# A change to a kernel

A Trainium2 kernel in raw Bass. Each change is traced through the code before it is run; then its result is given, and at the end why.

## The inputs

From the reference program:

~~~python
kernel_name = 'mk_vit_tower_cls_d1_tok_img1024_r4_6bd7bc'
~~~

The reference program's inputs, by name, type and shape:

~~~text
x: float32 [8, 5, 128, 128]
cls_tok: float32 [1, 1, 256]
L0_tok_W: float32 [320, 256]
L0_tok_gamma: float32 [256]
L0_attn_w_qkv: float32 [768, 256]
L0_attn_w_out: float32 [256, 256]
L0_attn_b_out: float32 [256]
L0_ffn_gamma: float32 [256]
L0_ffn_beta: float32 [256]
L0_ffn_router_w: float32 [8, 256]
L0_ffn_W1: float32 [8, 256, 1024]
L0_ffn_W2: float32 [8, 1024, 256]
~~~

## The kernel

This version passes the check below. Parts that the changes do not touch are left out, as marked.

~~~python
from contextlib import ExitStack
import concourse.bass as bass
import numpy as np
from concourse import mybir
F32 = mybir.dt.float32
BF16 = mybir.dt.bfloat16
I32 = mybir.dt.int32
ALU = mybir.AluOpType
ACT = mybir.ActivationFunctionType
AX = mybir.AxisListType
P = 128
B, C, IMG = 8, 5, 128
PATCH = 8
GRID = IMG // PATCH
D = 256
NTOK = GRID * GRID + 1
ROWS = B * NTOK
HEADS, HD = 16, 16
E, F = 8, 1024
KC = D // P
FT = 107
# ... lines 22 to 27 stand in the diff
GROUPS, GT = 4, 4
EPS = 1e-5
TEMP = 1.5
SLOTS = (2 * ROWS + E * (P - 1)) // P
QPART = [0, 0, 1, 1, 0, 2]
KPART = [0, 1, 0, 1, 2, 0]
# ... lines 34 to 40 stand in the diff
    0, 1, 2, 19, 36, 53, 70, 78, 95, 223, 263)
T_END = T_RESET + E * 17
def shape_tables():
    inv = (1.0 / 10000.0 ** (np.arange(0, HD, 2, dtype=np.float32) / np.float32(HD))).astype(np.float32)
    pos = np.minimum(np.arange(TT), NTOK - 1).astype(np.float32)
    ang = (inv[:, None] * pos[None, :]).astype(np.float32)
    lane = np.arange(P) % HD
    cos = np.cos(ang)[lane % (HD // 2)].astype(np.float32)
    sign = np.where(lane < HD // 2, -1.0, 1.0).astype(np.float32)
    sin = (np.sin(ang)[lane % (HD // 2)] * sign[:, None]).astype(np.float32)
    eye = np.eye(P, dtype=np.float32)
    tri = np.triu(np.ones((P, P), np.float32), 1)
    tab = np.zeros((P, T_END), np.float32)
    p = np.arange(P)
    tab[:, T_VM] = p != KT - 1
    tab[:, T_DUMMY] = ROWS + p
    tab[:, T_IDHI:T_IDHI + 17] = np.arange(17)
    tab[:, T_IDLO:T_IDLO + 17] = p[:, None]
    valid = np.ones((P, 17), np.float32)
    valid[B:, 16] = 0
    tab[:, T_VALID:T_VALID + 17] = valid
    tab[:, T_INV:T_INV + 17] = (1 - valid) * 8192
    tab[:, T_DESC:T_DESC + E] = E - np.arange(E)
    tab[:, T_J128:T_J128 + 17] = np.arange(17) * P
    tab[:, T_I128:T_I128 + P] = np.arange(P)
    tab[:, T_I40:T_I40 + SLOTS] = np.arange(SLOTS)
    tab[:, T_RESET:T_END] = np.tile(np.arange(17) != 0, E)
    return cos, sin, eye, tri, tab
class Steps:
    def __init__(self, eng, sem, apart=None):
        self.eng, self.sem, self.n, self.turn, self.apart = eng, sem, 0, 0, apart
    def done(self, ins, apart=None):
        ins.then_inc(self.sem, 1)
        self.n += 1
        wait(self.eng, self.sem, self.turn + self.n, apart or self.apart)
    def enter(self, turn, per):
        self.turn, self.start, self.per = turn * per, self.n, per
    def leave(self, turns):
        assert self.n - self.start == self.per, (self.n, self.start, self.per)
        self.n, self.turn = self.start + self.per * turns, 0
def wait(eng, sem, value, apart=None):
    if not isinstance(value, int) or value > 0:
        eng.wait_ge(sem, value)
        if apart is not None and not isinstance(value, int):
            eng.sem_inc(apart, 1)
def vit_block(nc, x, cls_tok, tok_w, tok_gamma, w_qkv, w_out, b_out, f_gamma, f_beta, router_w, w1, w2,
# ... lines 87 to 99 left out
        def add(self, name, shape, dt=F32):
            t = at(name, shape, dt, self.end)
            self.end += size(shape, dt)
            return t
    with ctx:
        keep = Region(base[0])
        h_tok = keep.add("h_tok", [P, 17, D])
# ... lines 107 to 109 left out
        onesb = keep.add("onesb", [P, P], BF16)
        tab = keep.add("tab", [P, T_END])
# ... lines 112 to 128 left out
        lgt = keep.add("lgt", [P, 17, E])
# ... lines 130 to 132 left out
        pt = ph.add("pt", [P, 8, 3 * TT])
        wqkv_t = ph.add("wqkv_t", [P, KC, 3 * D])
        cos = ph.add("cos", [P, TT])
        sin = ph.add("sin", [P, TT])
        st = Region(keep.end)
        oa = st.add("oa", [P, 2, 4, P])
        xn = st.add("xn", [P, 2, D])
        xnt = st.add("xnt", [P, 2, KC, P])
        ut = st.add("ut", [P, 2, D])
# ... lines 142 to 144 left out
        attn_t = ao.add("attn_t", [P, 4, B * TT])
        su = Region(at_start)
        wq_raw = su.add("wq_raw", [P, 6, D])
        wo_in = su.add("wo_in", [P, KC, D])
        wo_raw = su.add("wo_raw", [P, KC, 4, 4, 32])
        r_raw = su.add("r_raw", [E, D])
        tri_f = su.add("tri_f", [P, P])
        wt = su.add("wt", [FT, 3, D])
        xs = su.add("xs", [P, 2, NFEAT])
        xt = su.add("xt", [FT, 2, 3, P])
        zs = su.add("zs", [P, 2, D])
# ... lines 156 to 184 left out
        xg = fx.add("xg", [P, 2, D])
# ... lines 186 to 188 left out
        yb = fx.add("yb", [P, 2, D])
        W_EXPERT = KC * F * 4
# ... lines 191 to 193 left out
        w2_sb = wr.add("w2_sb", [P, E, F // P, D])
        assert wr.end <= nc.sbuf_usable_end and max(fx.end, ro.end) <= w_start
        first = -(-(ao.end - w_start) // W_EXPERT)
        EARLY = range(first, first + 3)
        OVER_AO = range(first)
        BEHIND = range(first + 3, E)
        ov = Region(w_start + (first + 3) * W_EXPERT)
        zt = ov.add("zt", [P, KC, B * TT])
        x_at = ov.end
        qs = ov.add("qs", [P, 2, HEADS, TT], BF16)
        parts = ov.add("parts", [P, 3, 4, TT], BF16)
# ... lines 205 to 216 stand in the diff
        mpt = ov.add("mpt", [KT, 2, 3, 3, 4], BF16)
        mtb = ov.add("mtb", [12, 2, TT], BF16)
        assert ov.end <= nc.sbuf_usable_end
        s_ps = ctx.enter_context(nc.psum_tensor("s_ps", [P, 2 * BANK], F32))
        st_ps = [ctx.enter_context(nc.psum_tensor(f"st_ps{i}", [P, 2 * BANK], F32)) for i in range(2)]
        o_ps = ctx.enter_context(nc.psum_tensor("o_ps", [P, BANK], F32))
        m_ps = ctx.enter_context(nc.psum_tensor("m_ps", [P, BANK], F32))
        bank = [s_ps[:, 0:BANK], s_ps[:, BANK:], st_ps[0][:, 0:BANK], st_ps[0][:, BANK:],
                st_ps[1][:, 0:BANK], st_ps[1][:, BANK:], o_ps[:, :], m_ps[:, :]]
        split_rows = nc.dram_tensor("split_rows", [3, 4, P, TT], BF16).ap()
        xn_rows = nc.dram_tensor("xn_rows", [ROWS, D], F32).ap()
        acc_rows = nc.dram_tensor("acc_rows", [ROWS + P, D], F32).ap()
        def sem(name):
            return ctx.enter_context(nc.semaphore(name))
        sp_passed, pool_passed, dve_passed = sem("sp_passed"), sem("pool_passed"), sem("dve_passed")
        tok_in = sem("tok_in")
        raw_in = sem("raw_in")
        small_in = sem("small_in")
        w_early_in = sem("w_early_in")
        w_late_in = sem("w_late_in")
        pool_step, dve_step, act_step = sem("pool_step"), sem("dve_step"), sem("act_step")
        setup_ready = sem("setup_ready")
# ... lines 239 to 244 stand in the diff
        z_ready, z_turned, zt_written = sem("z_ready"), sem("z_turned"), sem("zt_written")
        zt_done = sem("zt_done")
        proj_ready, rot_in, x_ready, p1_ready, r_ready, p2_ready, rot_done = (
            sem("proj_ready"), sem("rot_in"), sem("x_ready"), sem("p1_ready"), sem("r_ready"),
            sem("p2_ready"), sem("rot_done"))
        split_out, stack_in = sem("split_out"), sem("stack_in")
        zb_ready, v_ready, v_written = sem("zb_ready"), sem("v_ready"), sem("v_written")
# ... lines 252 to 258 stand in the diff
        base_ready, xn_ready, xn_turned, xnt_ready, lg_ready, lg_read = (
            sem("base_ready"), sem("xn_ready"), sem("xn_turned"), sem("xnt_ready"), sem("lg_ready"), sem("lg_read"))
        xn_out, acc_out = [sem("xn_out0"), sem("xn_out1")], sem("acc_out")
        ro_d, ex_ready, mask_ready, rank_ready, oh_ready, wp_ready, wv_ready, list_ready, route_done = (
            sem("ro_d"), sem("ex_ready"), sem("mask_ready"), sem("rank_ready"), sem("oh_ready"),
            sem("wp_ready"), sem("wv_ready"), sem("list_ready"), sem("route_done"))
        xg_in = [sem("xg_in0"), sem("xg_in1")]
        x_turned, xgt_ready, g1_ready, silu_done, t_ready, ht_ready, g2_ready, y_ready, y_added = (
            sem("x_turned"), sem("xgt_ready"), sem("g1_ready"), sem("silu_done"), sem("t_ready"),
            sem("ht_ready"), sem("g2_ready"), sem("y_ready"), sem("y_added"))
        out_done = sem("out_done")
# ... lines 270 to 272 left out
        zt_b = zt[:, :, :].rearrange("p k (b t) -> p k b t", t=TT)
        zt_grid = zt_b[:, :, :, 1:NTOK].rearrange("p k b (h w) -> p k b h w", w=GRID)
        at_b = attn_t[:, :, :].rearrange("p g (b t) -> p g b t", t=TT)
        at_grid = at_b[:, :, :, 1:NTOK].rearrange("p g b (h w) -> p g b h w", w=GRID)
        def has_s_kind(kind, j):
            return kind != "first" if j < LEAD else kind != "last"
        def s_of(b, j):
            return (b, j + LEAD) if j < LEAD else (b + 1, j - LEAD)
        def misc_uses(b, kind):
            uses = []
            if kind != "first":
                uses += [(1, "mt", b, 1), (5, "mt", b, 2), (9, "mt", b, 3)]
# ... lines 285 to 291 stand in the diff
            s, per = {"p": (rot_in, 4), "v": (v_written, 3), "mt": (mt_copied, 4)}[what]
            return s, b * per + n + 1
# ... lines 294 to 308 stand in the diff
                body(t0 + 1, (t0 + 1) % 2)
                t0 += 2
            if t0 < t1:
# ... lines 312 to 317 stand in the diff
            for b in range(B):
                sp.dma_start(xin[b * GRID:(b + 1) * GRID, :, :, :].rearrange("p (c r) w q -> p c (r w q)", c=C),
                             x[b].rearrange("c (h r) w -> h c (r w)", r=PATCH)).then_inc(tok_in, 16)
            sp.dma_start(wt[:, 0, :], tok_w[0:FT, :]).then_inc(tok_in, 16)
            sp.dma_start(wt[:, 1, :], tok_w[FT:2 * FT, :]).then_inc(tok_in, 16)
            sp.wait_ge(init_done, 1)
# ... lines 324 to 328 left out
            def store_split(bb):
                wait(sp, rot_done, 4 * (bb + 1), apart=sp_passed)
                wait(sp, stack_in, 16 * LOADS * bb)
                sp.dma_start(split_rows.rearrange("r c p t -> p r c t"), parts[:, :, :, :]).then_inc(split_out, 16)
            def load_stack(bb, par, cold):
                wait(sp, split_out, 16 * (bb + 1), apart=sp_passed)
                if not cold:
                    wait(sp, st_ready, HEADS * (bb - 1) + 1)
                    wait(sp, s_ready, HEADS * (bb - 1) + 1)
                for dst, c0, pick in ((qs, 0, QPART), (ks, 2, KPART)):
                    src = split_rows[:, c0:c0 + 2, :, :].rearrange("r c (h i) t -> r i (c h) t", i=HD)
                    for r, part in enumerate(pick):
                        sp.dma_start(dst[r * HD:(r + 1) * HD, par, :, :], src[part]).then_inc(stack_in, 16)
            def max_rows(bb, par, g):
                wait(sp, mt_copied, 4 * bb + g + 1)
                for r in range(MROWS):
                    sp.dma_start(qs[SPLIT + r:SPLIT + r + 1, par, 4 * g:4 * g + 4, :],
                                 mtb[4 * r:4 * r + 4, g % 2, :]).then_inc(mrow_in[g], 16)
            def turn(b, par, kind):
                if kind != "first":
                    max_rows(b, par, 1)
                    if kind != "last":
                        load_stack(b + 1, 1 - par, False)
                    max_rows(b, par, 2)
                    max_rows(b, par, 3)
                if kind != "last":
                    max_rows(b + 1, 1 - par, 0)
                if kind in ("first", "loop"):
                    store_split(b + 2)
            store_split(0)
            load_stack(0, 0, True)
            all_turns(sp, turn)
            sp.wait_ge(norm_done, PRE + 4 * B)
# ... lines 362 to 366 left out
            sp.wait_ge(oa_ready, TILES + 1)
# ... lines 368 to 370 left out
            acc_b = acc_rows[0:TILES * P].rearrange("(w b h) d -> b h w d", w=GRID, b=B)
            for b in range(B):
                sp.dma_start(out[b, 1:NTOK, :].rearrange("(h w) d -> h w d", w=GRID), acc_b[b]).then_inc(out_done, 16)
            sp.dma_start(out[:, 0, :], acc_rows[TILES * P:ROWS, :]).then_inc(out_done, 16)
            sp.wait_ge(out_done, 16 * (B + 1))
        @block.gpsimd
        def _(pool):
# ... lines 378 to 390 stand in the diff
                pool.tensor_tensor(out=rs[0:p, t0:t1], in0=rs[0:p, t0:t1], in1=mhalf[0:p, t0:t1],
                                   op=ALU.pow).then_inc(ready, 1)
            for g in range(GROUPS):
                pool.wait_ge(stats1, GT * (g + 1))
                rstd(mv1, rs1, GT * g, GT * (g + 1), P, rstd1)
                if g > 0:
                    pool.wait_ge(stats2, GT * g)
                    rstd(mv2, rs2, GT * (g - 1), GT * g, P, rstd2)
            pool.wait_ge(stats2, GT * GROUPS + 1)
            rstd(mv2, rs2, GT * (GROUPS - 1), GT * GROUPS + 1, P, rstd2)
            def turn_rot(bb, c):
                wait(pool, rot_in, 4 * bb + c + 1)
                s = c
                step.done(pool.tensor_tensor(out=rot2[:, s, :], in0=rot2[:, s, :], in1=sin[:, :], op=ALU.mult))
# ... lines 405 to 417 left out
            def max_parts(bb, g):
                s = g % 2
                wait(pool, s_read, HEADS * bb + 4 * g + 4, apart=pool_passed)
                wait(pool, mt_ready, 4 * bb + g - 1, apart=pool_passed)
                step.done(pool.tensor_scalar(mneg[:, s, :, :], mx[:, s, :, :], -1.0, None, ALU.mult))
# ... lines 423 to 427 left out
            def copy_z(bb):
                wait(pool, v_ready, 3 * bb, apart=pool_passed)
                pool.tensor_copy(zb[:, :, :], zt_b[:, :, bb, :]).then_inc(zb_ready, 1)
            PER_TURN = 4 + 4 * 4
            def turn(b, par, kind):
                if kind != "first":
                    max_parts(b, 2)
                mids = kind in ("first", "loop")
                if mids:
                    turn_rot(b + 2, 0)
                    turn_rot(b + 2, 1)
                    rest1(b + 2, 0)
                if kind != "first":
                    max_parts(b, 3)
                if mids:
                    rest2(b + 2, 0)
                    turn_rot(b + 2, 2)
                    rest1(b + 2, 1)
                if kind != "last":
                    copy_z(b + 1)
                if mids:
                    rest2(b + 2, 1)
                    turn_rot(b + 2, 3)
                    rest1(b + 2, 2)
                if kind != "last":
                    max_parts(b + 1, 0)
                if mids:
                    rest2(b + 2, 2)
                    rest1(b + 2, 3)
                    rest2(b + 2, 3)
                if kind != "last":
                    max_parts(b + 1, 1)
                if kind == "first":
                    pool.tensor_tensor(out=h_tok[:, 0:TILES, :], in0=h_tok[:, 0:TILES, :],
                                       in1=bout[:, :].unsqueeze(1).to_broadcast([P, TILES, D]),
# ... lines 463 to 468 stand in the diff
            rest1(0, 0)
            rest2(0, 0)
            turn_rot(0, 2)
            rest1(0, 1)
            rest2(0, 1)
            turn_rot(0, 3)
            rest1(0, 2)
# ... lines 476 to 489 stand in the diff
                rstd(mv1, rs1, GT * g, t1, P, rstd3)
                if g > 0:
                    pool.wait_ge(stats4, GT * g)
                    rstd(mv2, rs2, GT * (g - 1), GT * g, P, rstd4)
            pool.wait_ge(stats4, TILES + 1)
            rstd(mv2, rs2, GT * (GROUPS - 1), TILES + 1, P, rstd4)
            pool.wait_ge(wp_ready, 1)
            for n in (1, 2):
                pool.tensor_tensor(out=vals[:, :, 3 + n, :], in0=vals[:, :, 2, :],
                                   in1=wpart[:, n, :].unsqueeze(2).to_broadcast([P, 34, SLOTS]),
                                   op=ALU.mult).then_inc(wv_ready, 1)
# ... lines 501 to 504 left out
            def gather(t, par):
                wait(pool, x_turned, t - 1)
                wait(pool, xg_in[par], 8 * (t - par), apart=pool_passed)
# ... lines 508 to 510 left out
            def scatter(t, par):
                wait(pool, y_added, 16 * t, apart=pool_passed)
                step.done(pool.tensor_copy(s_idx[:, par, :], sid[:, bass.ds(t, 1)]))
                wait(pool, y_ready, t + 1, apart=pool_passed)
# ... lines 515 to 521 left out
            with pool.Fori(0, (SLOTS - 4) // 2, 1) as i:
                step.enter(i, 4)
# ... lines 524 to 526 left out
                step.leave((SLOTS - 4) // 2)
# ... lines 528 to 530 left out
        def _(act):
            act.dma_start(eye[:, :], eye_in).then_inc(tok_in, 16)
            act.dma_start(gam_t[:, :], tok_gamma.unsqueeze(0).to_broadcast([P, D])).then_inc(tok_in, 16)
            act.dma_start(h_tok[0:B, 16, :], cls_tok[0].to_broadcast([B, D])).then_inc(tok_in, 16)
# ... lines 535 to 538 left out
            act.dma_start(tab[:, :], tab_in).then_inc(small_in, 16)
            act.dma_start(cos[:, :], cos_in).then_inc(small_in, 16)
            act.dma_start(sin[:, :], sin_in).then_inc(small_in, 16)
            for dst, src in ((bout, b_out), (gam_f, f_gamma), (bet_f, f_beta)):
                act.dma_start(dst[:, :], src.unsqueeze(0).to_broadcast([P, D])).then_inc(small_in, 16)
            def copy_x(w, par):
                wait(act, tok_turned, w - 1)
                act.activation(xs[:, par, :].rearrange("p (r q) -> p r q", q=PATCH), xin[:, :, w, :],
                               ACT.Copy).then_inc(xs_ready, 1)
            def copy_h(w, par):
                wait(act, tok_proj, w + 1)
                act.activation(h_tok[:, w, :], bank[2 + par][:, 0:D], ACT.Copy).then_inc(h_raw, 1)
            def copy_zt(w, par):
                wait(act, z_turned, w + 1)
                src = bank[4 + par][:, 0:D].rearrange("p (k b h) -> p k b h", k=KC, b=B)
                for k in range(KC):
                    last = act.activation(zt_grid[:, k, :, :, w], src[:, k, :, :], ACT.Copy)
# ... lines 556 to 559 left out
            for g in range(GROUPS):
                if g < GROUPS - 1:
                    tile_pairs(act, GT * g, GT * (g + 1), lambda w, par: (copy_h(w, par), copy_x(w + 2, par)))
                else:
                    for w in range(GT * g, GT * (g + 1)):
                        copy_h(w, w % 2)
                        if w + 2 < TILES:
# ... lines 567 to 570 left out
            act.wait_ge(z_turned, TILES + 1)
            src = bank[4][:, 0:KC * B].rearrange("p (k b) -> p k b", k=KC)
            act.activation(zt_b[:, :, :, 0], src, ACT.Copy).then_inc(zt_written, 1)
            def part1(bb, c):
                wait(act, x_ready, 4 * bb + c + 1)
                if c == 0:
                    wait(act, split_out, 16 * bb)
                act.activation(parts[:, 0, c, :], rot1[:, c, :], ACT.Copy).then_inc(p1_ready, 1)
            def part2(bb, c):
                wait(act, r_ready, 4 * bb + c + 1)
                act.activation(parts[:, 1, c, :], rot2[:, c, :], ACT.Copy).then_inc(p2_ready, 1)
# ... lines 582 to 594 stand in the diff
                    if kind != "first":
                        n = HEADS * b + j
                        wait(act, st_ready, n + 1)
                        if j % 4 == 0:
                            wait(act, pv_done, PRE + 4 * b + j // 4 - 1)
                        act.activation(pt[0:KT, j % 8, :], st_ps[j % 2][0:KT, 0:3 * TT], ACT.Exp,
# ... lines 601 to 606 stand in the diff
                        if j in (8, 10, 12, 14):
                            part2(b + 2, (j - 8) // 2)
                    if kind != "last":
                        if j == 12:
                            copy_v(b + 1, 1 - par, 0)
# ... lines 612 to 625 stand in the diff
                wait(act, lg_ready, w - 1)
                act.activation(xnt[:, par, :, 0:p], bank[2 + par][:, 0:KC * p].rearrange("p (k q) -> p k q", k=KC),
                               ACT.Copy).then_inc(xnt_ready, 1)
            tile_pairs(act, 0, TILES, copy_xnt)
            copy_xnt(TILES, 0, B)
            act.wait_ge(base_ready, TILES + 1)
            act.dma_start(acc_rows[0:TILES * P].rearrange("(w p) d -> p w d", p=P), h_tok[:, 0:TILES, :]).then_inc(acc_out, 16)
            act.dma_start(acc_rows[TILES * P:ROWS, :], h_tok[0:B, TILES, :]).then_inc(acc_out, 16)
# ... lines 634 to 636 left out
            def copy_xgt(t, par):
                wait(act, x_turned, t + 1)
                act.activation(xgt[:, par, :, :], bank[4][:, 0:D].rearrange("p (k q) -> p k q", k=KC),
                               ACT.Copy).then_inc(xgt_ready, 1)
# ... lines 641 to 646 left out
            copy_xgt(0, 0)
            tile_pairs(act, 0, SLOTS - 2, lambda t, par: (silu(t, par), copy_xgt(t + 1, 1 - par)))
            silu(SLOTS - 2, 0)
            copy_xgt(SLOTS - 1, 1)
            silu(SLOTS - 1, 1)
# ... lines 652 to 657 stand in the diff
            for o in range(KC):
                dve.tensor_copy(wo_raw[:, o, :, :, 0:HD],
                                wo_in[:, o, :].rearrange("p (g j i) -> p g j i", g=4, j=4)).then_inc(raw_ready, 1)
            dve.wait_ge(tok_in, 16 * TOK_DMAS)
            dve.tensor_copy(eyeb[:, :], eye[:, :]).then_inc(raw_ready, 1)
            n = 0
            for o in range(0, 6, 2):
                n += 1
                dve.wait_ge(setup_ready, n)
                dve.tensor_copy(wqkv_t[:, :, o * P:(o + 2) * P].rearrange("p k (o q) -> p o k q", o=2),
                                bank[6 + n % 2].rearrange("p (o k q) -> p o k q", o=2, k=KC)).then_inc(setup_read, 1)
            for g in range(0, 4, 2):
                n += 1
                dve.wait_ge(setup_ready, n)
# ... lines 672 to 674 left out
            dve.wait_ge(setup_ready, n)
# ... lines 676 to 683 left out
            def stats(w, par, mv, done, p=P):
                step.done(dve.bn_stats(bst[0:p, par, :], h_tok[0:p, w, :]), apart=dve_passed)
                aggregate(w, par, mv, done, p)
            def norm(dst, src, w, mv, rs, p=P):
                return dve.tensor_scalar(dst, src, mv[0:p, w, 0:1], rs[0:p, w:w + 1] if isinstance(w, int)
                                         else rs[0:p, bass.ds(w, 1)], ALU.subtract, ALU.mult)
            def tok_stats(w, par):
                wait(dve, h_raw, w + 1, apart=dve_passed)
                stats(w, par, mv1, stats1)
            def tok_norm(w, par):
                step.done(norm(h_tok[:, w, :], h_tok[:, w, :], w, mv1, rs1))
                step.done(dve.tensor_tensor(out=h_tok[:, w, :], in0=h_tok[:, w, :], in1=gam_t[:, :], op=ALU.mult), apart=dve_passed)
# ... lines 696 to 699 left out
            def loop(g, body, per):
                if g == 0:
                    for w in range(GT):
                        body(w, w % 2)
                    return
                with dve.Fori(0, GT // 2, 1) as i:
                    step.enter(i, 2 * per)
                    for par in range(2):
                        body(2 * i + (GT * g + par), par)
                    step.leave(GT // 2)
            dve.wait_ge(init_done, 3)
            copy_xt(0, 0)
            for g in range(GROUPS + 2):
                if g < GROUPS - 1:
                    loop(g, lambda w, par: (copy_xt(w + 1, 1 - par), tok_stats(w, par)), 2)
                elif g == GROUPS - 1:
                    for w in range(GT * g, GT * (g + 1)):
                        if w + 1 < TILES:
                            copy_xt(w + 1, 1 - w % 2)
                        tok_stats(w, w % 2)
                if 1 <= g <= GROUPS:
                    dve.wait_ge(rstd1, g)
                    loop(g - 1, tok_norm, 4)
                    if g == GROUPS:
                        stats(16, 0, mv2, stats2, B)
                if g >= 2:
                    dve.wait_ge(rstd2, g - 1)
                    loop(g - 2, tok_z, 0)
            wait(dve, z_turned, TILES - 1)
            norm(zs[0:B, 0, :], h_tok[0:B, 16, :], 16, mv2, rs2, B).then_inc(z_ready, 1)
            dve.wait_ge(zt_written, TILES + 1)
# ... lines 731 to 737 stand in the diff
                dve.stream_shuffle(rot2[:, c, :], m_ps[:, 0:TT], ROTATE)
                dve.tensor_tensor(out=rot1[:, c, :], in0=m_ps[:, 0:TT], in1=cos[:, :], op=ALU.mult).then_inc(rot_in, 1)
            def maximum(bb, h):
                wait(dve, s_ready, HEADS * bb + h + 1)
                if h % 4 == 0:
                    wait(dve, mp_ready, 4 * bb + h // 4 - 1)
# ... lines 744 to 776 stand in the diff
            def residual(w, par, p=P):
                wait(dve, op_ready, w + 1)
                step.done(dve.tensor_tensor(out=h_tok[0:p, w, :], in0=bank[par][0:p, 0:D], in1=h_tok[0:p, w, :], op=ALU.add), apart=dve_passed)
                step.done(dve.bn_stats(bst[0:p, par, :], h_tok[0:p, w, :]), apart=dve_passed)
                aggregate(w, par, mv1, stats3, p)
            def norm_u(w, par, p=P):
                step.done(norm(ut[0:p, par, :], h_tok[0:p, w, :], w, mv1, rs1, p), apart=dve_passed)
                step.done(dve.bn_stats(bst[0:p, par, :], ut[0:p, par, :]), apart=dve_passed)
                aggregate(w, par, mv2, stats4, p)
            def norm_x(w, par, p=P):
# ... lines 787 to 791 left out
                step.done(dve.tensor_tensor(out=xn[0:p, par, :], in0=xn[0:p, par, :], in1=gam_f[0:p, :], op=ALU.mult))
                dve.tensor_tensor(out=xn[0:p, par, :], in0=xn[0:p, par, :], in1=bet_f[0:p, :], op=ALU.add).then_inc(xn_ready, 1)
            def copy_lg(w, par, p=P):
                wait(dve, lg_ready, w + 1)
                dve.tensor_copy(lgt[0:p, w, :], bank[4 + par][0:p, 0:E]).then_inc(lg_read, 1)
# ... lines 797 to 799 left out
            dve.wait_ge(norm_done, PRE + 4 * B)
            dve.wait_ge(bias_added, 2)
            copy_oa(0, 0)
            for g in range(GROUPS + 2):
                if g < GROUPS - 1:
                    loop(g, lambda w, par: (copy_oa(w + 1, 1 - par), residual(w, par)), 3)
                elif g == GROUPS - 1:
                    for w in range(GT * g, GT * (g + 1)):
                        if w + 1 < TILES:
                            copy_oa(w + 1, 1 - w % 2)
                        else:
                            wait(dve, op_ready, TILES - 1)
                            dve.tensor_copy(oa[:, 0, :, 0:B], at_b[:, :, :, 0]).then_inc(oa_ready, 1)
                        residual(w, w % 2)
                    residual(TILES, 0, B)
                if 1 <= g <= GROUPS:
                    dve.wait_ge(rstd3, g)
                    loop(g - 1, norm_u, 3)
                    if g == GROUPS:
                        norm_u(TILES, 0, B)
                if g >= 2:
# ... lines 821 to 826 left out
                    else:
                        loop(g - 2, norm_xl, 3)
            norm_x(TILES, 0, B)
            copy_lg(TILES - 1, 1)
            copy_lg(TILES, 0, B)
            def b17(ap):
                return ap.unsqueeze(2).to_broadcast([P, 17, E])
            desc = tab[:, T_DESC:T_DESC + E].unsqueeze(1).to_broadcast([P, 17, E])
            dve.wait_ge(lg_read, TILES + 1)
            step.done(dve.tensor_reduce(out=col[0][:, :], in_=lgt[:, :, :], op=ALU.max, axis=AX.X))
            dve.tensor_tensor(out=tmp8[:, :, :], in0=lgt[:, :, :], in1=b17(col[0][:, :]), op=ALU.subtract).then_inc(ro_d, 1)
            dve.wait_ge(ex_ready, 1)
            step.done(dve.tensor_reduce(out=col[0][:, :], in_=prob[:, :, :], op=ALU.add, axis=AX.X))
            step.done(dve.reciprocal(col[1][:, :], col[0][:, :]))
            step.done(dve.tensor_tensor(out=prob[:, :, :], in0=prob[:, :, :], in1=b17(col[1][:, :]), op=ALU.mult))
            for k in range(2):
                step.done(dve.tensor_reduce(out=topw[:, k, :], in_=prob[:, :, :], op=ALU.max, axis=AX.X))
                step.done(dve.tensor_tensor(out=tmp8[:, :, :], in0=prob[:, :, :], in1=b17(topw[:, k, :]), op=ALU.is_equal))
                step.done(dve.tensor_tensor(out=tmp8[:, :, :], in0=tmp8[:, :, :], in1=desc, op=ALU.mult))
# ... lines 846 to 851 left out
            dve.tensor_tensor(out=mask[:, :, :], in0=tmp8[:, :, :], in1=b17(tab[:, T_VALID:T_VALID + 17]),
                              op=ALU.mult).then_inc(mask_ready, 1)
# ... lines 854 to 919 left out
            def scale_y(t, par):
                wait(dve, g2_ready, t + 1)
                wait(dve, y_added, 16 * (t - 1))
                dve.tensor_scalar(yb[:, par, :], bank[5 + par][:, 0:D], lwt[:, bass.ds(t, 1)], None, ALU.mult).then_inc(y_ready, 1)
# ... lines 924 to 926 left out
        def _(pe):
# ... lines 928 to 932 left out
            for o in range(0, 6, 2):
# ... lines 934 to 939 left out
                last.then_inc(setup_ready, 1)
            pe.wait_ge(raw_ready, 3)
            for g in range(0, 4, 2):
# ... lines 943 to 949 left out
                last.then_inc(setup_ready, 1)
# ... lines 951 to 954 left out
            last.then_inc(setup_ready, 1)
            def turn_x(w, par):
                wait(pe, xs_ready, w + 1)
# ... lines 958 to 961 left out
            def project(w, par):
                wait(pe, xt_ready, w + 1)
                wait(pe, h_raw, w - 1)
                for c in range(3):
                    last = mm(bank[2 + par][:, 0:D], xt[:, par, c, :], wt[:, c, :], c == 0, c == 2)
# ... lines 967 to 974 left out
            for g in range(GROUPS):
                if g < GROUPS - 1:
                    tile_pairs(pe, GT * g, GT * (g + 1), lambda w, par: (turn_x(w + 1, 1 - par), project(w, par)))
                else:
                    for w in range(GT * g, GT * (g + 1)):
                        if w + 1 < TILES:
# ... lines 981 to 985 left out
            turn_z(TILES, 0, B)
            def wide(ps, lhs, rhs):
                for t in range(3):
                    l = lhs(t)
                    if t == 1:
                        a = BANK - TT
                        mm(ps[0:KT, TT:BANK], l, rhs[:, 0:a], True, True)
                        mm(ps[0:KT, BANK:2 * TT], l, rhs[:, a:TT], True, True)
                    else:
                        last = mm(ps[0:KT, t * TT:(t + 1) * TT], l, rhs, True, True)
                return last
            def scores(bb, par, h):
                if h == 0:
                    wait(pe, stack_in, 16 * LOADS * (bb + 1))
                wait(pe, s_read, HEADS * bb + h)
                wide(s_ps, lambda t: qs[0:SPLIT, par, h, t * KT:(t + 1) * KT], ks[0:SPLIT, par, h, :]).then_inc(s_ready, 1)
            def scores_t(bb, par, h):
# ... lines 1003 to 1020 stand in the diff
                s_, v_ = read_of(prev)
                wait(pe, s_, v_)
                if what == "p":
                    for k in range(KC):
                        last = mm(m_ps[:, 0:TT], wqkv_t[:, k, n_ * P:(n_ + 1) * P], zt_b[:, k, bb, :], k == 0, k == KC - 1)
                    last.then_inc(proj_ready, 1)
                elif what == "v":
                    wait(pe, zb_ready, bb + 1)
                    for k in range(KC):
                        last = mm(m_ps[0:KT, 0:D], zb[:, k, n_ * KT:(n_ + 1) * KT], wqkv_t[:, k, 2 * D:3 * D], k == 0, k == KC - 1)
                    last.then_inc(v_ready, 1)
                else:
                    wait(pe, mp_ready, 4 * bb + n_ + 1)
                    dst = m_ps[0:12, :].bitcast(BF16)
                    for t in range(3):
                        last = pe.transpose(dst[:, t * KT:(t + 1) * KT],
                                            mpt[:, n_ % 2, t, :, :].rearrange("p r h -> p (r h)"), eyeb[0:KT, 0:KT])
                    last.then_inc(mt_ready, 1)
            def turn(b, par, kind):
                uses = misc_uses(b, kind)
                prev = before(b, kind)
                for j in range(HEADS):
                    if has_s_kind(kind, j):
                        bb, h = s_of(b, j)
# ... lines 1045 to 1058 stand in the diff
                use = (0, "p", 0, c)
                if prev is None:
                    pe.wait_ge(setup_read, n)
                    for k in range(KC):
                        last = mm(m_ps[:, 0:TT], wqkv_t[:, k, c * P:(c + 1) * P], zt_b[:, k, 0, :], k == 0, k == KC - 1)
                    last.then_inc(proj_ready, 1)
                else:
                    misc(use, prev)
                prev = use
# ... lines 1068 to 1073 stand in the diff
                for g2 in range(4):
                    last = mm(bank[par][0:p, 0:D], oa[:, par, g2, 0:p], wo_t[:, g2, :], g2 == 0, g2 == 3)
                last.then_inc(op_ready, 1)
            def turn_xn(w, par, p=P):
                wait(pe, xn_ready, w + 1)
# ... lines 1079 to 1088 left out
            pe.wait_ge(norm_done, PRE + 4 * B)
            for g in range(GROUPS):
                tile_pairs(pe, GT * g, GT * (g + 1), out_project)
                if g == GROUPS - 1:
                    out_project(TILES, 0, B)
# ... lines 1094 to 1096 left out
            turn_xn(TILES, 0, B)
            logits(TILES, 0, B)
# ... lines 1099 to 1101 left out
            mm(bank[1][:, 0:17 * E], onesb[:, :], flat, True, True).then_inc(rank_ready, 1)
# ... lines 1103 to 1128 left out
            def gemm2(t, par, e):
                wait(pe, y_ready, t - 1)
                for c in range(F // P):
                    if c % 4 == 0:
                        wait(pe, ht_ready, 2 * t + c // 4 + 1)
                    last = mm(bank[5 + par][:, 0:D], ht[:, par, c, :], w2_sb[:, e, c, :], c == 0, c == F // P - 1)
# ... lines 1135 to 1172 left out
~~~

## The check

Each version is built for the chip and then run in the instruction-level simulator with its race detector on. The run must end, and the outputs must be finite and agree with the reference within bounds. A version can fail by a data race, a semaphore race, a deadlock, NaN or inf, wrong values, a read of memory that it has not written, or a refusal by the build. The simulator fills memory that was never written with NaN and refuses most reads of bytes that still belong to an earlier tile.

## Change 1, to the kernel above

~~~diff
--- before.py
+++ after.py
@@ -22,6 +22,7 @@
 NFEAT = C * PATCH * PATCH
 CUT = [0, FT, NFEAT - FT]
 TT = NTOK + 1
+OC = (TT + 31) // 32 * 32
 KT = TT // 3
 BANK = 512
 TILES = GRID
@@ -34,7 +35,7 @@
 SPLIT = HD * len(QPART)
 MROWS = 3
 LEAD = 8
-INIT = 9
+INIT = 10
 PRE = 2
 LOADS = 2 * len(QPART)
 T_VM, T_DUMMY, T_IDHI, T_IDLO, T_VALID, T_INV, T_DESC, T_J128, T_I128, T_I40, T_RESET = (
@@ -205,12 +206,14 @@
         xin = at("xin", [P, C * PATCH, GRID, PATCH], F32, x_at)
         assert x_at + size([P, C * PATCH, GRID, PATCH], F32) <= ov.end
         ks = ov.add("ks", [P, 2, HEADS, TT], BF16)
-        vv = ov.add("vv", [KT, 2, 3, HEADS, 32])
+        vv = ov.add("vv", [P, 2, 3, HEADS, 32])
         zb = ov.add("zb", [P, KC, TT])
         rot1 = ov.add("rot1", [P, 4, TT])
         rot2 = ov.add("rot2", [P, 4, TT])
-        rec = ov.add("rec", [P, TT])
-        shf = ov.add("shf", [P, TT])
+        ot = ov.add("ot", [P, OC])
+        oq = ov.add("oq", [P, OC])
+        ob = ov.add("ob", [P, OC])
+        rec = ov.add("rec", [P, OC // 32])
         mx = ov.add("mx", [KT, 2, 3, 4])
         mneg = ov.add("mneg", [KT, 2, 3, 4])
         mres = ov.add("mres", [KT, 3, 4])
@@ -239,6 +242,7 @@
         setup_read = sem("setup_read")
         raw_ready = sem("raw_ready")
         init_done = sem("init_done")
+        pt_cleared = sem("pt_cleared")
         xs_ready, tok_turned, xt_ready, tok_proj, h_raw = (
             sem("xs_ready"), sem("tok_turned"), sem("xt_ready"), sem("tok_proj"), sem("h_raw"))
         stats1, stats2, rstd1, rstd2 = sem("stats1"), sem("stats2"), sem("rstd1"), sem("rstd2")
@@ -252,7 +256,8 @@
         s_ready, s_read, mp_ready, mt_ready, mt_copied = (
             sem("s_ready"), sem("s_read"), sem("mp_ready"), sem("mt_ready"), sem("mt_copied"))
         mrow_in = [sem(f"mrow_in{g}") for g in range(4)]
-        st_ready, exp_done, pv_done, norm_done = sem("st_ready"), sem("exp_done"), sem("pv_done"), sem("norm_done")
+        st_ready, exp_done, pv_done, o_read, ob_ready, norm_done = (
+            sem("st_ready"), sem("exp_done"), sem("pv_done"), sem("o_read"), sem("ob_ready"), sem("norm_done"))
         bias_added = sem("bias_added")
         oa_ready, op_ready, h1_ready, oa_used = sem("oa_ready"), sem("op_ready"), sem("h1_ready"), None
         stats3, stats4, rstd3, rstd4 = sem("stats3"), sem("stats4"), sem("rstd3"), sem("rstd4")
@@ -285,7 +290,7 @@
             if kind in ("first", "loop"):
                 uses += [(4, "p", b + 2, 0), (6, "p", b + 2, 1), (8, "p", b + 2, 2), (10, "p", b + 2, 3)]
             if kind != "last":
-                uses += [(12, "v", b + 1, 0), (13, "mt", b + 1, 0), (13.5, "v", b + 1, 1), (15, "v", b + 1, 2)]
+                uses += [(12, "v", b + 1, 0), (13, "mt", b + 1, 0), (13.5, "v", b + 1, 1), (14, "v", b + 1, 2)]
             return sorted(uses, key=lambda u: u[0])
         def read_of(use):
             _, what, b, n = use
@@ -294,15 +299,23 @@
         def before(b, kind):
             if kind == "first":
                 return (0, "p", 0, 3)
-            return (15, "v", b, 2)
-        TURNS = [(-1, "first"), (None, "loop"), (B - 2, "short"), (B - 1, "last")]
-        def all_turns(eng, body):
+            return (14, "v", b, 2)
+        PASSES = (B - 4) // 2
+        def all_turns(eng, body, step=None, per=0):
             body(-1, 1, "first")
-            with eng.Fori(0, (B - 2) // 2, 1) as i:
-                for par in range(2):
-                    body(2 * i + par, par, "loop")
+            body(0, 0, "loop")
+            with eng.Fori(0, PASSES, 1) as i:
+                if step is not None:
+                    step.enter(i, 2 * per)
+                for par in (1, 0):
+                    body(2 * i + (2 - par), par, "loop")
+                if step is not None:
+                    step.leave(PASSES)
+            body(B - 3, 1, "loop")
             body(B - 2, 0, "short")
             body(B - 1, 1, "last")
+        def has_before(b):
+            return not isinstance(b, int) or b > 0
         def tile_pairs(eng, t0, t1, body):
             if t0 < 2:
                 body(t0, t0 % 2)
@@ -312,6 +325,8 @@
                 with eng.Fori(0, (t1 - t0) // 2, 1) as i:
                     body(2 * i + t0, t0 % 2)
                     body(2 * i + (t0 + 1), (t0 + 1) % 2)
+        ot_b = ot[:, :].rearrange("p (c i) -> p c i", i=32)
+        oq_b = oq[:, :].rearrange("p (c i) -> p c i", i=32)
         block = ctx.enter_context(nc.Block())
         @block.sync
         def _(sp):
@@ -378,13 +393,13 @@
             step = Steps(pool, pool_step, apart=pool_passed)
             pool.memset(wt[:, 2, :], 0.0).then_inc(init_done, 1)
             for n, (ap, value) in enumerate(((mv1[:, :, :], 1.0), (mv2[:, :, :], 1.0), (mhalf[:, :], -0.5),
-                                             (onesb[:, :], 1.0), (ks[SPLIT:SPLIT + MROWS, :, :, :], 1.0),
-                                             (vv[:, :, :, :, HD:32], 1.0), (lgt[:, :, :], 0.0))):
+                                             (onesb[:, :], 1.0), (ks[SPLIT:P, :, :, :], 1.0),
+                                             (vv[:, :, :, :, :], 1.0), (lgt[:, :, :], 0.0))):
                 pool.wait_ge(init_done, n + 1)
                 pool.memset(ap, value).then_inc(init_done, 1)
-            pool.wait_ge(init_done, INIT - 1)
+            pool.wait_ge(init_done, INIT - 2)
             pool.wait_ge(small_in, 16 * SMALL_DMAS)
-            pool.tensor_scalar(vv[:, :, 2, :, HD:32], vv[:, :, 2, :, HD:32], tab[0:KT, T_VM:T_VM + 1], None,
+            pool.tensor_scalar(vv[0:KT, :, 2, :, HD:32], vv[0:KT, :, 2, :, HD:32], tab[0:KT, T_VM:T_VM + 1], None,
                                ALU.mult).then_inc(init_done, 1)
             def rstd(mv, rs, t0, t1, p, ready):
                 step.done(pool.tensor_scalar(rs[0:p, t0:t1], mv[0:p, t0:t1, 1], EPS, None, ALU.add))
@@ -463,6 +478,10 @@
                                        op=ALU.add).then_inc(bias_added, 1)
                     pool.tensor_tensor(out=h_tok[0:B, 16, :], in0=h_tok[0:B, 16, :], in1=bout[0:B, :],
                                        op=ALU.add).then_inc(bias_added, 1)
+            pool.wait_ge(rstd2, GROUPS)
+            pool.wait_ge(xs_ready, TILES)
+            pool.memset(qs[SPLIT:P, :, :, :], 0.0).then_inc(init_done, 1)
+            pool.wait_ge(init_done, INIT)
             pool.wait_ge(zt_done, 1)
             turn_rot(0, 0)
             turn_rot(0, 1)
@@ -476,14 +495,7 @@
             rest2(0, 2)
             rest1(0, 3)
             rest2(0, 3)
-            turn(-1, 1, "first")
-            with pool.Fori(0, (B - 2) // 2, 1) as i:
-                step.enter(i, 2 * PER_TURN)
-                for par in range(2):
-                    turn(2 * i + par, par, "loop")
-                step.leave((B - 2) // 2)
-            turn(B - 2, 0, "short")
-            turn(B - 1, 1, "last")
+            all_turns(pool, turn, step, PER_TURN)
             for g in range(GROUPS):
                 t1 = GT * (g + 1) + (g == GROUPS - 1)
                 pool.wait_ge(stats3, t1)
@@ -582,13 +594,16 @@
             def copy_v(bb, par, t):
                 wait(act, v_ready, 3 * bb + t + 1)
                 wait(act, pv_done, PRE + 4 * (bb - 1))
-                dst = vv[:, par, t, :, 0:HD]
+                dst = vv[0:KT, par, t, :, 0:HD]
                 src = m_ps[0:KT, 0:D].rearrange("p (h i) -> p h i", i=HD)
                 scale = tab[0:KT, T_VM:T_VM + 1] if t == 2 else 1.0
                 act.activation(dst, src, ACT.Copy, scale=scale).then_inc(v_written, 1)
             def copy_mt(bb, g):
                 wait(act, mt_ready, 4 * bb + g + 1)
                 act.activation(mtb[:, g % 2, :], m_ps[0:12, :].bitcast(BF16)[:, 0:TT], ACT.Copy).then_inc(mt_copied, 1)
+            def copy_ob(bb, g):
+                wait(act, ob_ready, 4 * bb + g + 1)
+                act.activation(at_b[:, g, bb, :], ob[:, 0:TT], ACT.Copy).then_inc(norm_done, 1)
             def turn(b, par, kind):
                 mids = kind in ("first", "loop")
                 for j in range(HEADS):
@@ -601,6 +616,10 @@
                                        scale=1.0 / HD ** 0.5).then_inc(exp_done, 1)
                         if j in (1, 5, 9):
                             copy_mt(b, j // 4 + 1)
+                        if j in (1, 5) and has_before(b):
+                            copy_ob(b - 1, j // 4 + 2)
+                        if j in (9, 13):
+                            copy_ob(b, j // 4 - 2)
                     if mids:
                         if j in (6, 8, 10, 12):
                             part1(b + 2, (j - 6) // 2)
@@ -612,14 +631,17 @@
                         if j == 13:
                             copy_mt(b + 1, 0)
                             copy_v(b + 1, 1 - par, 1)
-                        if j == 15:
+                        if j == 14:
                             copy_v(b + 1, 1 - par, 2)
             act.wait_ge(init_done, INIT)
+            act.wait_ge(pt_cleared, 1)
             act.sem_inc(exp_done, PRE)
             for c in range(4):
                 part1(0, c)
                 part2(0, c)
             all_turns(act, turn)
+            copy_ob(B - 1, 2)
+            copy_ob(B - 1, 3)
             def copy_xnt(w, par, p=P):
                 wait(act, xn_turned, w + 1)
                 act.dma_start(xn_rows[bass.ds(w * P, p), :], xn[0:p, par, :]).then_inc(xn_out[par], 16)
@@ -652,6 +674,7 @@
         @block.vector
         def _(dve):
             step = Steps(dve, dve_step)
+            dve.memset(pt[64:P, :, :], 0.0).then_inc(pt_cleared, 1)
             step.done(dve.memset(wo_raw[:, :, :, :, :], 0.0))
             dve.wait_ge(raw_in, 16 * RAW_DMAS)
             step.done(dve.tensor_copy(trib[:, :], tri_f[:, :]))
@@ -731,7 +754,6 @@
             dve.tensor_copy(zt_b[:, :, :, NTOK], zt_b[:, :, :, NTOK - 1]).then_inc(zt_done, 1)
             ROTATE = [2 * i + 1 for i in range(8)] + [2 * i for i in range(8)]
             ROTATE = ROTATE + [HD + i for i in ROTATE]
-            SUMS = [HD + i for i in range(HD)] * 2
             def rotate(bb, c):
                 wait(dve, proj_ready, 4 * bb + c + 1)
                 wait(dve, rot_done, 4 * (bb - 1) + c + 1, apart=dve_passed)
@@ -744,33 +766,49 @@
                 dve.tensor_reduce(out=mx[:, (h // 4) % 2, :, h % 4],
                                   in_=s_ps[0:KT, 0:3 * TT].rearrange("p (q k) -> p q k", q=3),
                                   op=ALU.max, axis=AX.X).then_inc(s_read, 1)
-            def normalize(bb, g):
-                wait(dve, pv_done, PRE + 4 * bb + g + 1)
-                step.done(dve.reciprocal(rec[:, :], o_ps[:, 0:TT]), apart=dve_passed)
-                step.done(dve.stream_shuffle(shf[:, :], rec[:, :], SUMS))
-                dve.tensor_tensor(out=at_b[:, g, bb, :], in0=o_ps[:, 0:TT], in1=shf[:, :], op=ALU.mult).then_inc(norm_done, 1)
+            def normal(bb, g, stage):
+                if stage == 0:
+                    wait(dve, pv_done, PRE + 4 * bb + g + 1)
+                    dve.transpose(ot[:, :], o_ps[:, 0:OC]).then_inc(o_read, 1)
+                elif stage == 1:
+                    wait(dve, o_read, PRE + 4 * bb + g + 1)
+                    step.done(dve.reciprocal(rec[:, :], ot_b[:, :, HD]))
+                elif stage == 2:
+                    step.done(dve.tensor_tensor(out=oq_b[:, :, 0:HD], in0=ot_b[:, :, 0:HD],
+                                                in1=rec[:, :].unsqueeze(2).to_broadcast([P, OC // 32, HD]),
+                                                op=ALU.mult))
+                else:
+                    wait(dve, norm_done, PRE + 4 * bb + g)
+                    dve.transpose(ob[:, :], oq[:, :]).then_inc(ob_ready, 1)
             def turn(b, par, kind):
                 for j in range(HEADS):
+                    g, stage = (j - 6) // 4, (j - 6) % 4
+                    now = kind != "first" and (g >= 0 or has_before(b))
+                    bb = b if g >= 0 else b - 1
+                    if now and stage == 0:
+                        normal(bb, g % 4, 0)
                     if has_s_kind(kind, j):
                         maximum(*s_of(b, j))
-                    if kind != "first" and j in (6, 10, 14):
-                        normalize(b, j // 4 - 1)
+                    if now and stage == 0:
+                        normal(bb, g % 4, 1)
+                    elif now and stage == 1:
+                        normal(bb, g % 4, 2)
+                    elif now and stage == 2:
+                        normal(bb, g % 4, 3)
                     if kind in ("first", "loop") and j in (4, 6, 8, 10):
                         rotate(b + 2, (j - 4) // 2)
-                if kind != "first":
-                    normalize(b, 3)
+            step.done(dve.memset(oq[:, :], 0.0))
+            dve.wait_ge(setup_ready, 6)
+            step.done(dve.memset(o_ps[:, D:OC], 1.0))
             dve.wait_ge(small_in, 16 * SMALL_DMAS)
+            dve.sem_inc(o_read, PRE)
             dve.sem_inc(norm_done, PRE)
             for c in range(4):
                 rotate(0, c)
-            turn(-1, 1, "first")
-            with dve.Fori(0, (B - 2) // 2, 1) as i:
-                step.enter(i, 2 * 8)
-                for par in range(2):
-                    turn(2 * i + par, par, "loop")
-                step.leave((B - 2) // 2)
-            turn(B - 2, 0, "short")
-            turn(B - 1, 1, "last")
+            all_turns(dve, turn, step, 8)
+            normal(B - 1, 2, 3)
+            for stage in range(4):
+                normal(B - 1, 3, stage)
             def copy_oa(w, par):
                 wait(dve, op_ready, w - 1)
                 dve.tensor_copy(oa[:, par, :, :].rearrange("p g (b h) -> p g b h", b=B), at_grid[:, :, :, :, w]).then_inc(oa_ready, 1)
@@ -1003,18 +1041,17 @@
                 if h % 4 == 0:
                     wait(pe, mrow_in[h // 4], 16 * MROWS * (bb + 1))
                 wait(pe, exp_done, PRE + HEADS * bb + h - 1)
-                wide(st_ps[h % 2], lambda t: ks[0:SPLIT + MROWS, par, h, t * KT:(t + 1) * KT],
-                     qs[0:SPLIT + MROWS, par, h, :]).then_inc(st_ready, 1)
+                wide(st_ps[h % 2], lambda t: ks[:, par, h, t * KT:(t + 1) * KT], qs[:, par, h, :]).then_inc(st_ready, 1)
             def weigh(bb, par, g):
                 wait(pe, exp_done, PRE + HEADS * bb + 4 * g + 4)
                 if g == 0:
                     wait(pe, v_written, 3 * (bb + 1))
-                wait(pe, norm_done, PRE + 4 * bb + g)
+                wait(pe, o_read, PRE + 4 * bb + g)
                 for t in range(3):
                     for j in range(4):
                         h = 4 * g + j
                         last = mm(o_ps[32 * j:32 * j + 32, 0:TT], vv[:, par, t, h, :],
-                                  pt[0:KT, h % 8, t * TT:(t + 1) * TT], t == 0, t == 2)
+                                  pt[:, h % 8, t * TT:(t + 1) * TT], t == 0, t == 2)
                 last.then_inc(pv_done, 1)
             def misc(use, prev):
                 _, what, bb, n_ = use
@@ -1045,14 +1082,14 @@
                         scores(bb, par if j < LEAD else 1 - par, h)
                     if kind != "first":
                         scores_t(b, par, j)
+                        if j == 1 and has_before(b):
+                            weigh(b - 1, 1 - par, 3)
                         if j in (5, 9, 13):
                             weigh(b, par, j // 4 - 1)
                     for use in uses:
                         if int(use[0]) == j:
                             misc(use, prev)
                             prev = use
-                if kind != "first":
-                    weigh(b, par, 3)
             pe.wait_ge(zt_done, 1)
             prev = None
             for c in range(4):
@@ -1068,6 +1105,7 @@
             pe.wait_ge(init_done, INIT)
             pe.sem_inc(pv_done, PRE)
             all_turns(pe, turn)
+            weigh(B - 1, 1, 3)
             def out_project(w, par, p=P):
                 wait(pe, oa_ready, w + 1)
                 wait(pe, stats3, w - 1)
~~~

### Trace

1. Hunks in order.
- `OC` = 288 for TT = 258. `INIT` goes 9→10.
- `vv` takes P partitions. `ot`, `oq`, `ob` [P,288] and `rec` [P,9] replace the old `rec` and `shf`.
- New semaphores are `pt_cleared`, `o_read` and `ob_ready`.
- The third "v" use moves from 15 to 14. `all_turns` peels turns 0 and 5, and `has_before` is new.
- Pool widens the `ks` and `vv` memsets and adds one on `qs[SPLIT:P]`.
- ACT gains `copy_ob`. DVE gains the `pt` memset, the staged `normal`, and memsets of `oq` and `o_ps`.
- PE contracts over 128 partitions. `weigh` waits `o_read`, and group 3 moves into the next turn at j=1.

2. Turns. PASSES = 2. Turn 0 has par 0. For i=0, `2 * i + (2 - par)` gives 1 (par 1) and 2 (par 0). For i=1 it gives 3 and 4. Then come 5 with par 1, 6 short and 7 last. Parity equals b mod 2 throughout, and every b occurs once.

3. Does the step assertion hold on DVE? With `(j - 6) // 4` and `% 4`:
- j=0 runs stage 3 of (b-1,2).
- j=2 runs stages 0 and 1 of (b-1,3), j=3 stage 2, j=4 stage 3.
- j=6,7,8 and 10,11,12 do groups 0 and 1.
- j=14,15 start group 2.

Only stages 1 and 2 call `step.done`: four groups, 8 per turn, 16 per pass. `step.enter(i, 2 * per)` with per=8 matches. Turn 0 makes only 6, but stands outside the loop. Pool keeps `PER_TURN` twice per pass.

4. init_done. One memset of `wt`, seven in the loop (8), the `tensor_scalar` behind `INIT - 2` = 8 (9), and `qs` (10). The printed INIT waits on ACT and PE stand just before attention. The `qs` memset waits `rstd2` at 4 (three loop signals plus the last) and `xs_ready` at 16. Those come from the token phase, which needs nothing from the tenth increment. No cycle.

5. May `qs[SPLIT:P]` be cleared there? `xin` covers 20480 bytes from `x_at`, `qs` is 16512 bytes and `parts` 6192, so `xin` lies under both and ends before `ks`. `copy_x` is the reader of `xin`, and 16 `xs_ready` mean all reads ended. Rows 96–98 are later written by `max_rows` behind `mt_copied`, which ACT gives only after `act.wait_ge(init_done, INIT)`. `load_stack` writes rows 0–95. Ordered.

6. Contraction over 128 rows. `scores_t` rows 99–127 meet `ks` 1.0 and `qs` 0.0, adding 0. In `weigh`, `pt` rows 86–127 are 0 from `pt[64:P]` and `vv` rows there are 1.0. Exp rewrites `pt` rows 64–85 after `act.wait_ge(pt_cleared, 1)`. PE reaches `pt` only through `exp_done`, and reaches `vv` after INIT. `copy_v` writes rows 0–85 after INIT as well. No NaN row is read.

7. Is the transpose arithmetic right? The Trainium skill's VectorE page says DVE transposes independent 32×32 blocks. Partitions 32j..32j+31 hold one head: 16 values, then sums. Afterwards `ot_b[:, c, HD]` is the sum for token 32c+r at partition 32j+r, and `rec` has one value per block. The product goes into columns 0–15 of each block and the second transpose restores the layout. Rows 16–31 become 0 from the `oq` memset; they meet zero rows of `wo_t`. Columns 258–287 of `o_ps` hold 1.0 from `o_ps[:, D:OC]`, so they stay finite. Both 128 and 288 divide by 32.

8. Bank 6 before attention. Setup uses `bank[6 + n % 2]`, and signals number 3+2+1 = 6. The DVE memset waits `setup_ready` 6 and follows DVE's own setup work; token banks printed are 2–5. `step.done` completes it before `dve.sem_inc(o_read, PRE)`, and the first `weigh` waits `o_read` at 2. Its first matmul in each quadrant overwrites columns 256 and 257. No PE write meets the DVE access.

9. Buffers in the loop.
- `o_ps`: transpose waits `pv_done` PRE+4b+g+1, and the next `weigh` waits `o_read` of this read.
- `ot`, `rec`: stage 1 waits `o_read`; stage 2 completes before a later stage 0.
- `oq`: group g's stage 3 reads at j=8, and g+1's stage 2 writes at j=11. The PSUM page calls the VectorE queue strict FIFO, and the completed reciprocal at j=10 stands between.
- `ob`: stage 3 waits `norm_done` PRE+4b+g, so the previous `copy_ob` has finished.

Each reuse has its edge.

10. Could the new ACT–DVE–PE ring deadlock? Middle turn b:
- PE j=1 `weigh(b-1,3)` needs all exps of b-1 and `o_read` of (b-1,2), made by DVE at j=14 of b-1.
- ACT j=1 `copy_ob(b-1,2)` needs DVE j=0 stage 3, which waits for `copy_ob(b-1,1)` at ACT j=13 earlier.
- ACT j=4 exp waits `pv_done` PRE+4b, namely that weigh.
- DVE j=2 reads it, and DVE j=4 stage 3 waits ACT j=1. ACT j=5 waits DVE j=4.
- PE j=5 needs exps 0–3 and `o_read` from DVE j=2.
- ACT j=9 waits DVE j=8, which follows maximum (b+1,0). Its scores need `load_stack`, released by `mt_copied` from ACT j=1 and the split of the earlier turn, and `mp_ready` for (b,2), from DVE j=3.
- ACT j=13 waits DVE j=12, and that maximum needs pool's (b,3), from DVE j=7. PE j=14 waits `copy_v` 1 at ACT j=13.

Every edge points to an earlier slot.

11. Ends. At b=0, `has_before` drops stages before j=6, ACT's j=1,5 copies and PE's j=1 weigh together. After turn 7, PE runs `weigh(7,1,3)`, DVE the last stages, and ACT groups 2 and 3. `norm_done` reaches 2 + 32 = 34, the value all later stages await. DVE's own increment of 2 precedes every `ob_ready`, hence every ACT increment; no wait has two candidates.

12. `vv` reuse: `copy_v(b+1)` waits PRE+4b, all weighs of b-1, including the moved one. `m_ps`: `before` and the use at 14 agree, and ACT copies at j=14.

13. Space. `ov` drops 2064 bytes and adds 3456+36, a growth of 1428, ending at 83244 before padding. `w_start` and part of the keep sizes are left out, so the assertion cannot be totalled.

14. Waits with register values. `stream_shuffle` and `bn_stats` are preceded by `apart=dve_passed`, while the new `dve.transpose` waits have none. The Trainium skill does not say whether that matters, and no printed line gives a rule. It stays a residual risk.

15. Weighing. No fault follows from the printed lines. The riskiest new access is the transpose of all 288 columns of `o_ps`, closed by the `o_ps[:, D:OC]` memset and the `o_read` wait in `weigh`. Leftover doubt is the unseen space total and the bare waits before the transposes. The forecast is that the check is met.

Verdict before the run: it passes the check (chance of passing: 77 in 100).

### Result

The version passed the check.

## Why change 1 passed

A near version produced NaN or inf:

~~~text
NonfiniteError: rec_139 has 1920 nonfinite elements, 10.416666666666668%
~~~

From that version to this one:

~~~diff
--- before.py
+++ after.py
@@ -800,5 +800,5 @@
             step.done(dve.memset(oq[:, :], 0.0))
             dve.wait_ge(setup_ready, 6)
-            step.done(dve.memset(o_ps[:, D:OC], 0.0))
+            step.done(dve.memset(o_ps[:, D:OC], 1.0))
             dve.wait_ge(small_in, 16 * SMALL_DMAS)
             dve.sem_inc(o_read, PRE)
~~~

The easiest place to break is the tail of `o_ps`. `weigh` writes only `o_ps[32 * j:32 * j + 32, 0:TT]`, that is 258 columns, but `dve.transpose(ot[:, :], o_ps[:, 0:OC])` takes 288. The 30 columns beyond reach `ot_b[:, :, HD]` in the last block, and `dve.reciprocal(rec[:, :], ot_b[:, :, HD])` divides by them. `dve.memset(o_ps[:, D:OC], 1.0)` keeps those divisors at 1, and no matmul of `weigh` touches them.

The near version differs only in storing 0.0. The message fits exactly. The multiply broadcasts `rec` to [128, 9, 16], which is 18432 elements. Four quadrants with 30 lanes each give 120 reciprocals of zero, and 16 repeats make 1920, or 10.4167%.

The deciding rule comes from the code and the message: a reciprocal over padding needs a nonzero filler if a later instruction, here the multiply, reads those results, because the checker rejects nonfinite values in that read. The tail itself never reaches the result, since `copy_ob` reads `ob[:, 0:TT]`. By the code, the zero filler would therefore probably spoil only unused columns on a chip (not run).

The wait on `setup_ready` at 6 puts the memset after PE's setup use of bank 6, and `o_read` puts it before the first `weigh`.

The trace in hindsight. Step 7 decided it: columns 258 to 287 "hold 1.0" and "stay finite". It did not spell out that a zero there would become an infinite reciprocal, but it named the closing line. Step 8 closed the order of that memset. The recounts agree: 8 `step.done` calls per turn and 6 in turn 0, ten `init_done` increments, 34 for `norm_done`, 1428 bytes of growth and 83244 in all. The pass settles the doubts of step 13, which rested on left-out region sizes, and of step 14, about waits without `apart`, for the checker only.

To carry over. When a change pads a tile to 32×32 transpose blocks and then divides by part of it, check which columns no producer writes and that their filler is a safe divisor, even if the padded results are dropped later.
